# PSUM bank allocation and step order of the first layer's projection and global-maximum phase

A Trainium2 kernel in raw Bass, reviewed for correctness before it was run.

## The reference

~~~python
import numpy as np
import jax
import jax.numpy as jnp
def _softmax(x, axis=-1):
    return jax.nn.softmax(x, axis=axis)
def _gelu(x):
    return jax.nn.gelu(x, approximate=True)
def _silu(x):
    return jax.nn.silu(x)
def _sigmoid(x):
    return jax.nn.sigmoid(x)
def _layernorm(x, axis=-1, eps=1e-5):
    m = jnp.mean(x, axis=axis, keepdims=True)
    v = jnp.var(x, axis=axis, keepdims=True)
    return (x - m) / jnp.sqrt(v + eps)
def _scatter_add(tgt, idx, src, axis=0):
    return tgt.at[idx].add(src)
def _segment_sum(src, seg, n):
    return jax.ops.segment_sum(src, seg, n)
kernel_name = 'mk_conv_seq_d2_conv_nchw256_6929dd'
def setup_inputs(seed: int = 0):
    np.random.seed(seed)
    _w = jnp.asarray
    def _rec_inputs():
        import jax
        import jax.numpy as jnp
        _gk = jax.random.key(seed)
        x = -0.0002928 + 1 * jax.random.normal(jax.random.fold_in(_gk, 1), (4, 256, 64, 64), jnp.float32)
        return x
    x = _rec_inputs()
    def _L0_conv_setup():
        import jax, jax.numpy as jnp
        import numpy as np
        B, C, H, W = (4, 256, 64, 64)
        C4 = C // 4
        def _conv1x1(x, w, b):
            return jnp.einsum('bchw,oc->bohw', x, w) + b[None, :, None, None]
        key = jax.random.key(seed)
        ks = jax.random.split(key, 10)
        s_in = 1.0 / np.sqrt(C)
        s_mid = 1.0 / np.sqrt(C4)
        return {'x': jax.random.normal(ks[0], (B, C, H, W), dtype=jnp.float32), 'Wq': jax.random.normal(ks[1], (C4, C), dtype=jnp.float32) * s_in, 'bq': jax.random.normal(ks[2], (C4,), dtype=jnp.float32) * s_in, 'Wk': jax.random.normal(ks[3], (C4, C), dtype=jnp.float32) * s_in, 'bk': jax.random.normal(ks[4], (C4,), dtype=jnp.float32) * s_in, 'Wv': jax.random.normal(ks[5], (C4, C), dtype=jnp.float32) * s_in, 'bv': jax.random.normal(ks[6], (C4,), dtype=jnp.float32) * s_in, 'Wo': jax.random.normal(ks[7], (C, C4), dtype=jnp.float32) * s_mid, 'bo': jax.random.normal(ks[8], (C,), dtype=jnp.float32) * s_mid, 'gamma': jnp.full((1,), 0.5, dtype=jnp.float32)}
    _L0_conv_all = _L0_conv_setup()
    _L0_conv_in = {k: v for k, v in _L0_conv_all.items() if k in ('Wq', 'bq', 'Wk', 'bk', 'Wv', 'bv', 'Wo', 'bo', 'gamma', )}
    del _L0_conv_all
    def _L1_conv_setup():
        import jax, jax.numpy as jnp
        import numpy as np
        B, C, H, W = (4, 256, 64, 64)
        D = C // 8
        key = jax.random.key(seed)
        ks = jax.random.split(key, 8)
        s = 0.02
        return {'x': jax.random.normal(ks[0], (B, C, H, W), dtype=jnp.float32), 'Wq': jax.random.normal(ks[1], (D, C), dtype=jnp.float32) * s, 'bq': jax.random.normal(ks[2], (D,), dtype=jnp.float32) * s, 'Wk': jax.random.normal(ks[3], (D, C), dtype=jnp.float32) * s, 'bk': jax.random.normal(ks[4], (D,), dtype=jnp.float32) * s, 'Wv': jax.random.normal(ks[5], (C, C), dtype=jnp.float32) * s, 'bv': jax.random.normal(ks[6], (C,), dtype=jnp.float32) * s, 'gamma': jax.random.normal(ks[7], (1,), dtype=jnp.float32)}
    _L1_conv_all = _L1_conv_setup()
    _L1_conv_in = {k: v for k, v in _L1_conv_all.items() if k in ('Wq', 'bq', 'Wk', 'bk', 'Wv', 'bv', 'gamma', )}
    del _L1_conv_all
    return {
        "x": x,
        "L0_conv_Wq": _L0_conv_in["Wq"],
        "L0_conv_bq": _L0_conv_in["bq"],
        "L0_conv_Wk": _L0_conv_in["Wk"],
        "L0_conv_bk": _L0_conv_in["bk"],
        "L0_conv_Wv": _L0_conv_in["Wv"],
        "L0_conv_bv": _L0_conv_in["bv"],
        "L0_conv_Wo": _L0_conv_in["Wo"],
        "L0_conv_bo": _L0_conv_in["bo"],
        "L0_conv_gamma": _L0_conv_in["gamma"],
        "L1_conv_Wq": _L1_conv_in["Wq"],
        "L1_conv_bq": _L1_conv_in["bq"],
        "L1_conv_Wk": _L1_conv_in["Wk"],
        "L1_conv_bk": _L1_conv_in["bk"],
        "L1_conv_Wv": _L1_conv_in["Wv"],
        "L1_conv_bv": _L1_conv_in["bv"],
        "L1_conv_gamma": _L1_conv_in["gamma"],
    }
def reference(x, L0_conv_Wq, L0_conv_bq, L0_conv_Wk, L0_conv_bk, L0_conv_Wv, L0_conv_bv, L0_conv_Wo, L0_conv_bo, L0_conv_gamma, L1_conv_Wq, L1_conv_bq, L1_conv_Wk, L1_conv_bk, L1_conv_Wv, L1_conv_bv, L1_conv_gamma):
    import jax
    import jax.numpy as jnp
    def _L0_conv_ref(x, Wq, bq, Wk, bk, Wv, bv, Wo, bo, gamma):
        import jax, jax.numpy as jnp
        import numpy as np
        B, C, H, W = (4, 256, 64, 64)
        C4 = C // 4
        def _conv1x1(x, w, b):
            return jnp.einsum('bchw,oc->bohw', x, w) + b[None, :, None, None]
        b, c, h, w = x.shape
        hw = h * w
        q = _conv1x1(x, Wq, bq).reshape(b, -1, hw)
        k = _conv1x1(x, Wk, bk).reshape(b, -1, hw)
        v = _conv1x1(x, Wv, bv).reshape(b, -1, hw)
        energy = jnp.einsum('bcn,bcm->bnm', q, k)
        att = jax.nn.softmax(energy.reshape(b, hw * hw), axis=-1).reshape(b, hw, hw)
        out = jnp.einsum('bcm,bmn->bcn', v, att).reshape(b, -1, h, w)
        out = _conv1x1(out, Wo, bo)
        return gamma[0] * out + x
    def _L1_conv_ref(x, Wq, bq, Wk, bk, Wv, bv, gamma):
        import jax, jax.numpy as jnp
        import numpy as np
        B, C, H, W = (4, 256, 64, 64)
        D = C // 8
        b, c, h, w = x.shape
        n = h * w
        xf = x.reshape(b, c, n)
        q = jnp.einsum('dc,bcn->bdn', Wq, xf) + bq[None, :, None]
        k = jnp.einsum('dc,bcn->bdn', Wk, xf) + bk[None, :, None]
        v = jnp.einsum('ec,bcn->ben', Wv, xf) + bv[None, :, None]
        energy = jnp.einsum('bdi,bdj->bij', q, k)
        attention = jax.nn.softmax(energy, axis=-1)
        out = jnp.einsum('bcj,bij->bci', v, attention)
        out = out.reshape(b, c, h, w)
        return gamma[0] * out + x
    def _gn(v, G=32, eps=1e-5):
        B_, C_, H_, W_ = v.shape
        g = v.reshape(B_, G, C_ // G, H_, W_)
        m = jnp.mean(g, axis=(2, 3, 4), keepdims=True)
        s = jnp.var(g, axis=(2, 3, 4), keepdims=True)
        return ((g - m) / jnp.sqrt(s + eps)).reshape(v.shape)
    def _ln_c(v, eps=1e-6):
        m = jnp.mean(v, axis=1, keepdims=True)
        s = jnp.var(v, axis=1, keepdims=True)
        return (v - m) / jnp.sqrt(s + eps)
    def _ln_t(v, eps=1e-5):
        m = jnp.mean(v, axis=-1, keepdims=True)
        s = jnp.var(v, axis=-1, keepdims=True)
        return (v - m) / jnp.sqrt(s + eps)
    def _to_tokens(v):
        B_, C_, H_, W_ = v.shape
        return v.reshape(B_, C_, H_ * W_).transpose(0, 2, 1)
    def _from_tokens(t, like):
        B_, C_, H_, W_ = like.shape
        return t.transpose(0, 2, 1).reshape(B_, C_, H_, W_)
    x = _L0_conv_ref(x, L0_conv_Wq, L0_conv_bq, L0_conv_Wk, L0_conv_bk, L0_conv_Wv, L0_conv_bv, L0_conv_Wo, L0_conv_bo, L0_conv_gamma)
    x = _L1_conv_ref(x, L1_conv_Wq, L1_conv_bq, L1_conv_Wk, L1_conv_bk, L1_conv_Wv, L1_conv_bv, L1_conv_gamma)
    return x
_drawn_inputs = setup_inputs
def setup_inputs(seed=0):
    import zlib
    import numpy as np
    out = dict(_drawn_inputs(seed))
    spreads = {}
    factors = {'L0_conv_Wq': 8.0,
     'L0_conv_bq': 8.0,
     'L0_conv_Wk': 8.0,
     'L0_conv_bk': 8.0,
     'L0_conv_Wv': 7.669,
     'L0_conv_bv': 8.0,
     'L0_conv_Wo': 8.0,
     'L1_conv_Wq': 8.0,
     'L1_conv_bq': 8.0,
     'L1_conv_Wk': 8.0,
     'L1_conv_bk': 64.0,
     'L1_conv_Wv': 8.0,
     'L1_conv_bv': 64.0}
    for name, (base, spread) in spreads.items():
        noise = np.random.default_rng([zlib.crc32(name.encode()), seed]).standard_normal(out[name].shape)
        drawn = base * np.exp(spread * noise) if base else spread * noise
        out[name] = jnp.asarray(drawn.astype(out[name].dtype))
    for name, factor in factors.items():
        out[name] = (out[name] * factor).astype(out[name].dtype)
    return out
~~~

## The kernel before

This version passed the check below.

~~~python
import concourse.bass as bass
from concourse import mybir
from contextlib import ExitStack
F32 = mybir.dt.float32
F32R = mybir.dt.float32r
ALU = mybir.AluOpType
ACT = mybir.ActivationFunctionType
AX = mybir.AxisListType
P = 128
BATCH, C, N = 4, 256, 4096
CT = C // P
D0, D1 = C // 4, C // 8
NT = N // P
BANK = 512
NC = N // BANK
TPC = BANK // P
WIDE = 1024
WIDES = N // WIDE
TPW = WIDE // P
CPW = WIDE // BANK
MTILES = NT * WIDES
def order_of_maxima():
    def quarters(part):
        return [("project", n, i) for n in range(part * CPW, (part + 1) * CPW) for i in range(4)]
    steps = quarters(0) + [("low", n) for n in range(CPW)]
    count = 0
    for p in range(WIDES):
        tiles = [(t, p) for t in range((p + 1) * TPW)]
        tiles += [(t, q) for q in range(p) for t in range(p * TPW, (p + 1) * TPW)]
        todo = quarters(p + 1) if p + 1 < WIDES else []
        every = max(1, (len(tiles) - 2) // len(todo)) if todo else 0
        behind = []
        for i, (t, q) in enumerate(tiles):
            steps.append(("max", count, t, q))
            count += 1
            for due in [d for d in behind if d[1] <= i]:
                steps.append(("low", due[0]))
                behind.remove(due)
            for _ in range(2 if p == 0 else 1):
                if todo and i % every == 0:
                    step = todo.pop(0)
                    steps.append(step)
                    if step[2] == 3:
                        behind.append((step[1], i + 2))
        steps += todo + [("low", d[0]) for d in behind]
    return steps
E0W = 1024
E0CH = N // E0W
STEPS0 = E0CH * NT
PAIRS = NT // 2
STEPS1 = NC * PAIRS
K1 = 3 * D1
K1R = K1 + 2
SLOTS = 4
LAG0 = 3
EBUF = 3
UNITS = TPC * NC
UNIT_AT = {2: range(0, 2)} | {u: range(2 + 3 * (u - 3), 2 + 3 * (u - 2)) for u in range(3, 13)}
ROWS_AT = 14
BQK0, BQK1, BO0, BV1, G0, G1, NPC = 0, 1, 2, 4, 6, 7, 8
def build(nc, x, wqk0, wv0, wo0, bv0, wqk1, wv1, percol, ident_d, out):
    ctx = ExitStack()
    with ctx:
        def sb(name, shape, dt):
            return ctx.enter_context(nc.sbuf_tensor(name, shape, dt))
        def sem(name):
            return ctx.enter_context(nc.semaphore(name))
        xs = sb("xs", [P, CT, N], F32)
        qs = sb("qs", [P, N], F32R)
        ks = sb("ks", [P, N], F32R)
        vs = sb("vs", [P, NT * 2 * C], F32R)
        v0 = vs[:, 0:NT * 2 * D0].rearrange("p (t h c) -> p t h c", t=NT, h=2)
        k0lo = vs[0:D0, N:2 * N]
        v1 = vs[:, :].rearrange("p (t h c) -> p t h c", t=NT, h=2)
        att = sb("att", [P, N], F32)
        zacc = att[:, 0:2 * BANK]
        raw = att[:, 2 * BANK:4 * BANK].rearrange("p (h n) -> p h n", h=CT)
        prob = sb("prob", [P, SLOTS, E0W], F32)
        phi = sb("phi", [P, SLOTS, E0W], F32R)
        plo = sb("plo", [P, SLOTS, E0W], F32R)
        vtmp = prob[:, 0:2, 0:TPC * D0]
        wqk0s = sb("wqk0s", [P, CT, 2 * D0], F32)
        wv0s = sb("wv0s", [P, CT, D0], F32)
        wo0s = sb("wo0s", [P, C], F32)
        bv0s = sb("bv0s", [1, D0], F32)
        wqk1s = sb("wqk1s", [P, CT, 2 * D1], F32)
        wv1s = sb("wv1s", [P, CT, C], F32)
        pc = sb("pc", [P, NPC], F32)
        ident = sb("ident", [P, P], F32)
        gbo = sb("gbo", [P, CT], F32)
        gbv = sb("gbv", [P, CT], F32)
        ones = sb("ones", [P, P], F32)
        zeros = sb("zeros", [P, 2 * BANK], F32)
        rmax = sb("rmax", [P, MTILES], F32)
        sums = sb("sums", [P, STEPS0], F32)
        gmax = sb("gmax", [P, 1], F32)
        gmax_all = sb("gmax_all", [P, 1], F32)
        neg_max = sb("neg_max", [P, 1], F32)
        psum0 = sb("psum0", [P, 1], F32)
        psum0_all = sb("psum0_all", [P, 1], F32)
        rsum0 = sb("rsum0", [P, 1], F32)
        gscale0 = sb("gscale0", [P, 1], F32)
        unit_max = sb("unit_max", [P, TPC, NC], F32)
        row_max = sb("row_max", [P, TPC], F32)
        neg_rows = sb("neg_rows", [P, TPC, 2], F32R)
        qnext = sb("qnext", [K1, BANK], F32R)
        rz = sb("rz", [P, TPC], F32)
        rzg = sb("rzg", [P, TPC], F32)
        ps = ctx.enter_context(nc.psum_tensor("ps", [P, 8, BANK], F32))
        x_loaded = [sem(f"x_loaded{n}") for n in range(NC)]
        w_loaded = sem("w_loaded")
        consts_set = sem("consts_set")
        passed = sem("passed")
        out_stored = sem("out_stored")
        p0_qk = sem("p0_qk")
        p0_v = sem("p0_v")
        p0_hi = sem("p0_hi")
        p0_lo = sem("p0_lo")
        p0_vhi = sem("p0_vhi")
        p0_vlo = sem("p0_vlo")
        m_energy = sem("m_energy")
        m_free = sem("m_free")
        gmax_full = sem("gmax_full")
        neg_set = sem("neg_set")
        x_biased = sem("x_biased")
        s0_energy = sem("s0_energy")
        s0_exp = sem("s0_exp")
        s0_hi = sem("s0_hi")
        s0_lo = sem("s0_lo")
        s0_av = sem("s0_av")
        s0_out = sem("s0_out")
        sum_part = sem("sum_part")
        sum_full = sem("sum_full")
        rsum_set = sem("rsum_set")
        scale_set = sem("scale_set")
        wo_done = sem("wo_done")
        x1_ready = sem("x1_ready")
        p1_qk = sem("p1_qk")
        p1_v = sem("p1_v")
        p1_hi = sem("p1_hi")
        p1_vhi = sem("p1_vhi")
        p1_lo = sem("p1_lo")
        p1_vlo = sem("p1_vlo")
        ones_set = sem("ones_set")
        unit_energy = sem("unit_energy")
        unit_free = sem("unit_free")
        qnext_set = sem("qnext_set")
        rows_max = sem("rows_max")
        rows_hi = sem("rows_hi")
        rows_lo = sem("rows_lo")
        rows_t = sem("rows_t")
        rows_in = sem("rows_in")
        s1_energy = sem("s1_energy")
        s1_exp = sem("s1_exp")
        s1_lo = sem("s1_lo")
        s1_sum = sem("s1_sum")
        s1_av = sem("s1_av")
        s1_out = sem("s1_out")
        z_part = sem("z_part")
        z_recip = sem("z_recip")
        z_scale = sem("z_scale")
        z_rows = sem("z_rows")
        y_scaled = sem("y_scaled")
        y_ready = sem("y_ready")
        def cols(n, w=BANK):
            return bass.ds(n * w, w)
        def settled(engine):
            engine.sem_inc(passed, 1)
        ORDER0 = order_of_maxima()
        block = ctx.enter_context(nc.Block())
        @block.sync
        def _(sp):
            sp.dma_start(xs[:, :, 0:BANK], x[0, :, :, 0:BANK]).then_inc(x_loaded[0], 16)
            for dst, src in ((wqk0s, wqk0), (wv0s, wv0), (wo0s, wo0), (bv0s, bv0), (wqk1s, wqk1),
                             (wv1s, wv1), (pc, percol), (ident, ident_d)):
                sp.dma_start(dst[:], src).then_inc(w_loaded, 16)
            for n in range(1, NC):
                sp.dma_start(xs[:, :, n * BANK:(n + 1) * BANK],
                             x[0, :, :, n * BANK:(n + 1) * BANK]).then_inc(x_loaded[n], 16)
            with sp.Fori(0, BATCH - 1) as b:
                for n in range(NC):
                    c = slice(n * BANK, (n + 1) * BANK)
                    sp.wait_ge(y_ready, b * NC + (n + 2))
                    sp.dma_start(out[bass.ds(b, 1), :, :, c], xs[:, :, c]).then_inc(out_stored, 16)
                    sp.wait_ge(out_stored, b * (16 * NC) + 16 * (n + 1))
                    sp.dma_start(xs[:, :, c], x[bass.ds(b + 1, 1), :, :, c]).then_inc(x_loaded[n], 16)
            for n in range(NC):
                c = slice(n * BANK, (n + 1) * BANK)
                sp.wait_ge(y_ready, (BATCH - 1) * NC + n + 2)
                sp.dma_start(out[BATCH - 1, :, :, c], xs[:, :, c]).then_inc(out_stored, 16)
            sp.wait_ge(out_stored, 16 * NC * BATCH)
        @block.tensor
        def _(pe):
            mm = nc.tensor.matmul
            def project(dst, w, n):
                for c in range(CT):
                    last = mm(dst, w[:, c, :], xs[:, c, n * BANK:(n + 1) * BANK], start=c == 0, stop=c == CT - 1)
                return last
            def energy0(dst, t, n0):
                for k in range(2):
                    mm(dst[:, k, :], qs[:, t * P:(t + 1) * P], ks[:, bass.ds(n0 + k * BANK, BANK)],
                       start=True, stop=False)
                for k in range(2):
                    last = mm(dst[:, k, :], qs[0:D0, t * P:(t + 1) * P],
                              k0lo[:, bass.ds(n0 + k * BANK, BANK)], start=False, stop=True)
                return last
            pe.wait_ge(consts_set, 2)
            pe.wait_ge(w_loaded, 16 * 8)
            pe.sem_inc(s0_av, SLOTS)
            pe.sem_inc(s1_av, SLOTS)
            pe.sem_inc(z_part, 1)
            with pe.Fori(0, BATCH) as b:
                pe.wait_ge(y_ready, b * NC + 1)
                def project0(n, quarter):
                    c = slice(n * BANK, (n + 1) * BANK)
                    if quarter == 0:
                        pe.wait_ge(x_loaded[n], b * 16 + 16)
                        if n >= 2:
                            pe.wait_ge(p0_lo, b * NC + (n - 1))
                    if quarter < CT:
                        last = mm(ps[:, n % 2, :], wqk0s[:, quarter, :], xs[:, quarter, c],
                                  start=quarter == 0, stop=quarter == CT - 1)
                        if quarter == CT - 1:
                            last.then_inc(p0_qk, 1)
                        return
                    if quarter == CT and n >= 2:
                        pe.wait_ge(p0_vhi, b * (2 * NC) + (2 * n - 2))
                    for t in range(TPC // 2 * (quarter - CT), TPC // 2 * (quarter - CT + 1)):
                        dst = ps[:, 2 + n % 2, t * D0:(t + 1) * D0]
                        for k in range(CT):
                            m = (n * TPC + t) * P
                            mm(dst, xs[:, k, m:m + P], wv0s[:, k, :], start=k == 0, stop=False)
                        last = mm(dst, ones[0:1, :], bv0s[:], start=False, stop=True)
                    if quarter == 3:
                        last.then_inc(p0_v, 1)
                parts = -1
                for what, *at in ORDER0:
                    if what == "project":
                        project0(*at)
                    elif what == "max":
                        k, t, q = at
                        if max(t // TPW, q) > parts:
                            parts = max(t // TPW, q)
                            pe.wait_ge(p0_lo, b * NC + CPW * (parts + 1))
                        pe.wait_ge(m_free, b * (MTILES + 1) + (k + 1))
                        s = 4 + 2 * (k % 2)
                        energy0(ps[:, s:s + 2, :], t, q * WIDE).then_inc(m_energy, 1)
                pe.wait_ge(p0_vhi, b * (2 * NC) + 2 * NC)
                pe.wait_ge(m_free, b * (MTILES + 1) + (MTILES + 2))
                pe.wait_ge(p0_vlo, b * NC + NC)
                def energies0(t, h):
                    energy0(ps[:, 2 * (t % EBUF):2 * (t % EBUF) + 2, :], t, h * E0W).then_inc(s0_energy, 1)
                def attend0(t, h):
                    pe.wait_ge(s0_lo, b * STEPS0 + h * NT + (t + 1 + SLOTS))
                    if t == 0:
                        pe.wait_ge(s0_out, b * E0CH + h + 1)
                    for part in (phi, plo):
                        for k in range(E0W // BANK):
                            last = mm(ps[:, 6 + k, :], v0[:, t, :, :].rearrange("p h c -> p (h c)"),
                                      part[:, t % SLOTS, k * BANK:(k + 1) * BANK],
                                      start=t == 0 and part is phi, stop=t == NT - 1 and part is plo)
                    last.then_inc(s0_av, 1)
                def chunk0(h, final):
                    for t in range(NT):
                        ahead = t + LAG0
                        if ahead < NT or not final:
                            tile = ahead % NT
                            before = ahead - EBUF if ahead < NT else (NT - 1 - (NT - 1 - tile) % EBUF)
                            pe.wait_ge(s0_exp, b * STEPS0 + h * NT + (before + 1))
                            energies0(tile, h + 1 if ahead >= NT else h)
                        attend0(t, h)
                for t in range(LAG0):
                    energies0(t, 0)
                with pe.Fori(0, E0CH - 1) as h:
                    chunk0(h, False)
                chunk0(E0CH - 1, True)
                pe.wait_ge(s0_out, b * E0CH + (E0CH + 1))
                def project_out(n):
                    for k in range(CT):
                        last = mm(ps[:, k, :], wo0s[:, k * P:(k + 1) * P], att[:, n * BANK:(n + 1) * BANK],
                                  start=True, stop=True)
                    last.then_inc(wo_done, 1)
                def unit(k, chunk, weights, bank):
                    pe.wait_ge(unit_free, b * (NC * UNITS) + chunk * UNITS + (k + 1))
                    i, j = divmod(k, NC)
                    mm(ps[:, bank + k % 2, :], weights(i), ks[0:K1, j * BANK:(j + 1) * BANK],
                       start=True, stop=True).then_inc(unit_energy, 1)
                def first_unit(i, j):
                    pe.wait_ge(unit_free, b * (NC * UNITS) + (j * TPC + i + 1))
                    mm(ps[:, 2 + i % 2, :], qs[0:K1, i * P:(i + 1) * P], ks[0:K1, j * BANK:(j + 1) * BANK],
                       start=True, stop=True).then_inc(unit_energy, 1)
                project_out(0)
                for n in range(NC):
                    pe.wait_ge(x1_ready, b * NC + (n + 1))
                    if n >= 2:
                        pe.wait_ge(p1_lo, b * NC + (n - 1))
                    project(ps[0:2 * D1, 4 + n % 2, :], wqk1s, n).then_inc(p1_qk, 1)
                    if n + 1 < NC:
                        project_out(n + 1)
                    if n >= 1:
                        pe.wait_ge(p1_vlo, b * NC + n)
                    for t in range(TPC):
                        for k in range(CT):
                            m = (n * TPC + t) * P
                            last = mm(ps[:, 6 + t // 2, (t % 2) * C:(t % 2 + 1) * C], xs[:, k, m:m + P],
                                      wv1s[:, k, :], start=k == 0, stop=k == CT - 1)
                        if t == TPC - 1:
                            last.then_inc(p1_v, 1)
                        if n >= 1:
                            if t == 0:
                                pe.wait_ge(p1_lo, b * NC + n)
                            first_unit(t, n - 1)
                pe.wait_ge(p1_lo, b * NC + NC)
                for i in range(TPC):
                    first_unit(i, NC - 1)
                def turn_rows(n):
                    pe.wait_ge(rows_lo, b * NC + n + 1)
                    for q in range(TPC):
                        last = mm(ps[0:2, 7, q * P:(q + 1) * P], neg_rows[:, q, :].bitcast(F32), ident[:],
                                  start=True, stop=True)
                    last.then_inc(rows_t, 1)
                def energies1(u, n):
                    for j in range(2):
                        t = 2 * u + j
                        last = mm(ps[:, 2 * (u % 2) + j, :], ks[0:K1R, t * P:(t + 1) * P],
                                  qs[0:K1R, cols(n)], start=True, stop=True)
                    last.then_inc(s1_energy, 1)
                def chunk1(n, final):
                    for u in range(PAIRS):
                        if u == ROWS_AT and not final:
                            turn_rows(n + 1)
                        if u + 1 < PAIRS or not final:
                            pe.wait_ge(s1_exp, b * (2 * STEPS1) + n * (2 * PAIRS) + (2 * u + 2))
                            if u + 1 == PAIRS:
                                pe.wait_ge(rows_in, b * NC + n + 2)
                            energies1((u + 1) % PAIRS, n + 1 if u + 1 == PAIRS else n)
                        if u == PAIRS - 1:
                            pe.wait_ge(s1_sum, b * STEPS1 + n * PAIRS + (PAIRS + SLOTS))
                            for q in range(TPC):
                                for j in range(2):
                                    last = mm(ps[:, 6, q:q + 1],
                                              zacc[:, j * BANK + q * P:j * BANK + (q + 1) * P], ones[:, 0:1],
                                              start=j == 0, stop=j == 1)
                            last.then_inc(z_part, 1)
                        units = [] if final else list(UNIT_AT.get(u, ()))
                        if units and u == min(UNIT_AT):
                            pe.wait_ge(qnext_set, b * (NC - 1) + n + 1)
                            pe.wait_ge(y_scaled, b * NC + n + 1)
                        pe.wait_ge(s1_exp, b * (2 * STEPS1) + n * (2 * PAIRS) + (2 * u + 2 + 2))
                        if u == 0:
                            pe.wait_ge(s1_out, b * NC + n + 1)
                        for part, lo in ((phi, 0), (phi, 1), (plo, 0)):
                            if part is plo:
                                pe.wait_ge(s1_lo, b * STEPS1 + n * PAIRS + (u + 1 + SLOTS))
                            for j in range(2):
                                for k in range(CT):
                                    last = mm(ps[:, 4 + k, :], v1[:, 2 * u + j, lo, k * P:(k + 1) * P],
                                              part[:, u % SLOTS, j * BANK:(j + 1) * BANK],
                                              start=u == 0 and j == 0 and part is phi and lo == 0,
                                              stop=u == PAIRS - 1 and j == 1 and part is plo)
                            if part is plo:
                                last.then_inc(s1_av, 1)
                            if units:
                                unit(units.pop(0), n + 1, lambda i: qnext[:, i * P:(i + 1) * P], 6)
                    pe.wait_ge(z_scale, b * NC + n + 1)
                    for q in range(TPC):
                        last = mm(ps[:, 7, q * P:(q + 1) * P], rzg[:, q:q + 1].to_broadcast([P, P]), ident[:],
                                  start=True, stop=True)
                    last.then_inc(z_rows, 1)
                pe.wait_ge(p1_vlo, b * NC + NC)
                turn_rows(0)
                pe.wait_ge(rows_in, b * NC + 1)
                pe.wait_ge(ones_set, b + 1)
                energies1(0, 0)
                with pe.Fori(0, NC - 1) as n:
                    chunk1(n, False)
                chunk1(NC - 1, True)
        @block.scalar
        def _(act):
            act.sem_inc(s1_exp, 2)
            act.sem_inc(s0_out, 1)
            act.sem_inc(s1_out, 1)
            act.wait_ge(w_loaded, 16 * 8)
            with act.Fori(0, BATCH) as b:
                for n in range(NC):
                    c = slice(n * BANK, (n + 1) * BANK)
                    s = n % 2
                    act.wait_ge(p0_qk, b * NC + (n + 1))
                    nc.scalar.activation(qs[0:D0, c], ps[0:D0, s, :], ACT.Identity,
                                         bias=pc[0:D0, BQK0:BQK0 + 1])
                    for half in (0, D0):
                        last = nc.scalar.activation(ks[half:half + D0, c], ps[D0:P, s, :], ACT.Identity,
                                                    bias=pc[D0:P, BQK0:BQK0 + 1])
                    last.then_inc(p0_hi, 1)
                    act.wait_ge(p0_v, b * NC + (n + 1))
                    if n >= 2:
                        act.wait_ge(p0_vlo, b * NC + (n - 1))
                    nc.scalar.copy(vtmp[:, s, :], ps[:, 2 + s, 0:TPC * D0]).then_inc(p0_vhi, 1)
                    nc.scalar.copy(v0[:, n * TPC:(n + 1) * TPC, 0, :],
                                   ps[:, 2 + s, 0:TPC * D0].rearrange("p (t c) -> p t c", c=D0)).then_inc(p0_vhi, 1)
                act.wait_ge(p0_v, b * NC + NC)
                act.wait_ge(consts_set, 4)
                for k in range(CT):
                    nc.scalar.activation(xs[:, k, :], xs[:, k, :], ACT.Identity,
                                         bias=gbo[:, k:k + 1]).then_inc(x_biased, 1)
                act.wait_ge(gmax_full, b + 1)
                nc.scalar.mul(neg_max[:], gmax_all[:], -1.0).then_inc(neg_set, 1)
                act.wait_ge(neg_set, b + 1)
                def exp0(t, h):
                    act.wait_ge(s0_energy, b * STEPS0 + h * NT + (t + 1))
                    act.wait_ge(s0_lo, b * STEPS0 + h * NT + (t + 1))
                    s = 2 * (t % NT % EBUF)
                    nc.scalar.activation(prob[:, t % SLOTS, :].rearrange("p (k n) -> p k n", k=2),
                                         ps[:, s:s + 2, :], ACT.Exp, bias=neg_max[:],
                                         accum_out=sums[:, bass.ds(h * NT + t, 1)]).then_inc(s0_exp, 1)
                def move_out0(h):
                    act.wait_ge(s0_av, b * STEPS0 + h * NT + (NT + SLOTS))
                    nc.scalar.copy(att[:, bass.ds(h * E0W, E0W)].rearrange("p (k n) -> p k n", k=2),
                                   ps[:, 6:8, :]).then_inc(s0_out, 1)
                for t in range(LAG0):
                    exp0(t, 0)
                with act.Fori(0, E0CH - 1) as h:
                    for t in range(LAG0, NT + LAG0):
                        exp0(t, h)
                    move_out0(h)
                for t in range(LAG0, NT):
                    exp0(t, E0CH - 1)
                move_out0(E0CH - 1)
                for n in range(NC):
                    c = slice(n * BANK, (n + 1) * BANK)
                    act.wait_ge(p1_qk, b * NC + (n + 1))
                    for dst, rows, src in ((qs, 0, 0), (qs, 2, 0), (ks, 0, 1), (ks, 1, 1)):
                        last = nc.scalar.activation(dst[rows * D1:(rows + 1) * D1, c],
                                                    ps[src * D1:(src + 1) * D1, 4 + n % 2, :], ACT.Identity,
                                                    bias=pc[src * D1:(src + 1) * D1, BQK1:BQK1 + 1])
                    last.then_inc(p1_hi, 1)
                    act.wait_ge(p1_v, b * NC + (n + 1))
                    nc.scalar.copy(v1[:, n * TPC:(n + 1) * TPC, 0, :],
                                   ps[:, 6:8, :].rearrange("p k (t c) -> p (k t) c", c=C)).then_inc(p1_vhi, 1)
                def insert_rows(n):
                    act.wait_ge(rows_t, b * NC + n + 1)
                    nc.scalar.copy(qs[K1:K1R, cols(n)], ps[0:2, 7, :]).then_inc(rows_in, 1)
                def exp1(u, n):
                    act.wait_ge(s1_energy, b * STEPS1 + n * PAIRS + (u + 1))
                    act.wait_ge(s1_lo, b * STEPS1 + n * PAIRS + (u + 1))
                    act.wait_ge(s1_sum, b * STEPS1 + n * PAIRS + (u + 1))
                    s = 2 * (u % 2)
                    nc.scalar.activation(prob[:, u % SLOTS, :].rearrange("p (k n) -> p k n", k=2),
                                         ps[:, s:s + 2, :], ACT.Exp).then_inc(s1_exp, 1)
                    act.wait_ge(s1_av, b * STEPS1 + n * PAIRS + (u + 1))
                    nc.scalar.activation(phi[:, u % SLOTS, :].rearrange("p (k n) -> p k n", k=2),
                                         ps[:, s:s + 2, :], ACT.Exp).then_inc(s1_exp, 1)
                def chunk1(n, final):
                    for u in range(PAIRS):
                        if u + 1 < PAIRS or not final:
                            exp1(u + 1, n)
                        if u == ROWS_AT and not final:
                            insert_rows(n + 1)
                    act.wait_ge(s1_av, b * STEPS1 + n * PAIRS + (PAIRS + SLOTS))
                    nc.scalar.copy(raw, ps[:, 4:6, :]).then_inc(s1_out, 1)
                insert_rows(0)
                exp1(0, 0)
                with act.Fori(0, NC - 1) as n:
                    chunk1(n, False)
                chunk1(NC - 1, True)
        @block.gpsimd
        def _(pool):
            pool.wait_ge(consts_set, 1)
            pool.sem_inc(s1_sum, SLOTS)
            with pool.Fori(0, BATCH) as b:
                for n in range(NC):
                    pool.wait_ge(p0_vhi, b * (2 * NC) + (2 * n + 2))
                    nc.gpsimd.tensor_tensor(v0[:, n * TPC:(n + 1) * TPC, 1, :],
                                            vtmp[:, n % 2, :].rearrange("p (t c) -> p t c", c=D0),
                                            v0[:, n * TPC:(n + 1) * TPC, 0, :].bitcast(F32),
                                            ALU.subtract).then_inc(p0_vlo, 1)
                pool.wait_ge(m_free, b * (MTILES + 1) + (MTILES + 3))
                settled(pool)
                nc.gpsimd.partition_all_reduce(gmax_all[:], gmax[:], P,
                                               bass.bass_isa.ReduceOp.max).then_inc(gmax_full, 1)
                with pool.Fori(0, E0CH) as h:
                    for t in range(NT):
                        pool.wait_ge(s0_exp, b * STEPS0 + h * NT + (t + 1))
                        pool.wait_ge(s0_av, b * STEPS0 + h * NT + (t + 1))
                        settled(pool)
                        nc.gpsimd.tensor_scalar(phi[:, t % SLOTS, :], prob[:, t % SLOTS, :], 1.0, 0.0,
                                                ALU.mult, ALU.add).then_inc(s0_hi, 1)
                pool.wait_ge(sum_part, b + 1)
                settled(pool)
                nc.gpsimd.partition_all_reduce(psum0_all[:], psum0[:], P,
                                               bass.bass_isa.ReduceOp.add).then_inc(sum_full, 1)
                pool.wait_ge(s0_av, b * STEPS0 + (STEPS0 + SLOTS))
                pool.wait_ge(sum_full, b + 1)
                settled(pool)
                nc.gpsimd.memset(ks[K1:K1R, :].bitcast(F32), 1.0).then_inc(ones_set, 1)
                with pool.Fori(0, NC) as n:
                    pool.wait_ge(z_part, b * NC + (n + 1))
                    for u in range(PAIRS):
                        pool.wait_ge(s1_exp, b * (2 * STEPS1) + n * (2 * PAIRS) + (2 * u + 1 + 2))
                        if u >= 1:
                            pool.wait_ge(s1_sum, b * STEPS1 + n * PAIRS + (u + SLOTS))
                        nc.gpsimd.tensor_tensor(zacc, zacc if u else zeros[:], prob[:, u % SLOTS, :],
                                                ALU.add).then_inc(s1_sum, 1)
        @block.vector
        def _(dve):
            nc.vector.memset(zeros[:], 0.0).then_inc(consts_set, 1)
            nc.vector.memset(ones[:], 1.0).then_inc(consts_set, 1)
            dve.sem_inc(m_free, 2)
            dve.sem_inc(s0_lo, SLOTS)
            dve.sem_inc(s1_lo, SLOTS)
            dve.sem_inc(unit_free, 2)
            dve.sem_inc(y_scaled, 1)
            dve.sem_inc(y_ready, 1)
            dve.wait_ge(w_loaded, 16 * 8)
            nc.vector.tensor_scalar(gbo[:], pc[:, BO0:BO0 + CT], pc[:, G0:G0 + 1], None,
                                    ALU.mult).then_inc(consts_set, 1)
            nc.vector.tensor_scalar(gbv[:], pc[:, BV1:BV1 + CT], pc[:, G1:G1 + 1], None,
                                    ALU.mult).then_inc(consts_set, 1)
            with dve.Fori(0, BATCH) as b:
                def low(out, src, bias, hi):
                    return nc.vector.scalar_tensor_tensor(out=out, in0=src, scalar=bias, in1=hi.bitcast(F32),
                                                          op0=ALU.add, op1=ALU.subtract)
                for what, *at in ORDER0:
                    if what == "low":
                        [n] = at
                        c = slice(n * BANK, (n + 1) * BANK)
                        dve.wait_ge(p0_hi, b * NC + (n + 1))
                        low(qs[D0:P, c], ps[0:D0, n % 2, :], pc[0:D0, BQK0:BQK0 + 1], qs[0:D0, c])
                        low(k0lo[:, c], ps[D0:P, n % 2, :], pc[D0:P, BQK0:BQK0 + 1],
                            ks[D0:P, c]).then_inc(p0_lo, 1)
                    elif what == "max":
                        k = at[0]
                        dve.wait_ge(m_energy, b * MTILES + (k + 1))
                        s = 4 + 2 * (k % 2)
                        nc.vector.tensor_reduce(rmax[:, k:k + 1], ps[:, s:s + 2, :], AX.XY,
                                                ALU.max).then_inc(m_free, 1)
                dve.wait_ge(m_free, b * (MTILES + 1) + (MTILES + 2))
                nc.vector.tensor_reduce(gmax[:], rmax[:], AX.X, ALU.max).then_inc(m_free, 1)
                with dve.Fori(0, E0CH) as h:
                    for t in range(NT):
                        dve.wait_ge(s0_hi, b * STEPS0 + h * NT + (t + 1))
                        nc.vector.tensor_tensor(plo[:, t % SLOTS, :], prob[:, t % SLOTS, :],
                                                phi[:, t % SLOTS, :].bitcast(F32),
                                                ALU.subtract).then_inc(s0_lo, 1)
                dve.wait_ge(s0_exp, b * STEPS0 + STEPS0)
                nc.vector.tensor_reduce(psum0[:], sums[:], AX.X, ALU.add).then_inc(sum_part, 1)
                dve.wait_ge(sum_full, b + 1)
                nc.vector.reciprocal(rsum0[:], psum0_all[:]).then_inc(rsum_set, 1)
                dve.wait_ge(rsum_set, b + 1)
                nc.vector.tensor_scalar(gscale0[:], rsum0[:], pc[:, G0:G0 + 1], None,
                                        ALU.mult).then_inc(scale_set, 1)
                dve.wait_ge(scale_set, b + 1)
                dve.wait_ge(x_biased, b * CT + CT)
                def input1(n):
                    c = slice(n * BANK, (n + 1) * BANK)
                    dve.wait_ge(wo_done, b * NC + (n + 1))
                    nc.vector.scalar_tensor_tensor(out=xs[:, :, c], in0=ps[:, 0:2, :], scalar=gscale0[:],
                                                   in1=xs[:, :, c], op0=ALU.mult, op1=ALU.add).then_inc(x1_ready, 1)
                def reduce_unit(k, chunk, i, j, bank):
                    dve.wait_ge(unit_energy, b * (NC * UNITS) + chunk * UNITS + (k + 1))
                    nc.vector.tensor_reduce(unit_max[:, i, j:j + 1], ps[:, bank + k % 2, :], AX.X,
                                            ALU.max).then_inc(unit_free, 1)
                input1(0)
                for n in range(NC):
                    c = slice(n * BANK, (n + 1) * BANK)
                    dve.wait_ge(p1_hi, b * NC + (n + 1))
                    low(qs[D1:2 * D1, c], ps[0:D1, 4 + n % 2, :], pc[0:D1, BQK1:BQK1 + 1], qs[0:D1, c])
                    low(ks[2 * D1:K1, c], ps[D1:2 * D1, 4 + n % 2, :], pc[D1:2 * D1, BQK1:BQK1 + 1],
                        ks[D1:2 * D1, c]).then_inc(p1_lo, 1)
                    if n + 1 < NC:
                        input1(n + 1)
                    if n >= 1:
                        for i in range(TPC):
                            reduce_unit((n - 1) * TPC + i, 0, i, n - 1, 2)
                    dve.wait_ge(p1_vhi, b * NC + (n + 1))
                    nc.vector.tensor_tensor(v1[:, n * TPC:(n + 1) * TPC, 1, :],
                                            ps[:, 6:8, :].rearrange("p k (t c) -> p (k t) c", c=C),
                                            v1[:, n * TPC:(n + 1) * TPC, 0, :].bitcast(F32),
                                            ALU.subtract).then_inc(p1_vlo, 1)
                for i in range(TPC):
                    reduce_unit((NC - 1) * TPC + i, 0, i, NC - 1, 2)
                def split_rows(n):
                    dve.wait_ge(unit_free, b * (NC * UNITS) + n * UNITS + (UNITS + 2))
                    nc.vector.tensor_reduce(row_max[:], unit_max[:], AX.X, ALU.max).then_inc(rows_max, 1)
                    dve.wait_ge(rows_max, b * NC + n + 1)
                    nc.vector.tensor_scalar(neg_rows[:, :, 0], row_max[:], -1.0, None,
                                            ALU.mult).then_inc(rows_hi, 1)
                    dve.wait_ge(rows_hi, b * NC + n + 1)
                    nc.vector.scalar_tensor_tensor(out=neg_rows[:, :, 1], in0=row_max[:], scalar=-1.0,
                                                   in1=neg_rows[:, :, 0].bitcast(F32), op0=ALU.mult,
                                                   op1=ALU.subtract).then_inc(rows_lo, 1)
                def low1(u, n):
                    dve.wait_ge(s1_exp, b * (2 * STEPS1) + n * (2 * PAIRS) + (2 * u + 2 + 2))
                    nc.vector.tensor_tensor(plo[:, u % SLOTS, :], prob[:, u % SLOTS, :],
                                            phi[:, u % SLOTS, :].bitcast(F32),
                                            ALU.subtract).then_inc(s1_lo, 1)
                def chunk1(n, final):
                    if not final:
                        nc.vector.tensor_copy(qnext[:], qs[0:K1, cols(n + 1)]).then_inc(qnext_set, 1)
                    for u in range(PAIRS):
                        if u == PAIRS - 1:
                            dve.wait_ge(z_part, b * NC + n + 2)
                            nc.vector.reciprocal(rz[:], ps[:, 6, 0:TPC]).then_inc(z_recip, 1)
                            dve.wait_ge(z_recip, b * NC + n + 1)
                            nc.vector.tensor_scalar(rzg[:], rz[:], pc[:, G1:G1 + 1], None,
                                                    ALU.mult).then_inc(z_scale, 1)
                        units = [] if final else list(UNIT_AT.get(u, ()))
                        for k in units[:2]:
                            reduce_unit(k, n + 1, *divmod(k, NC), 6)
                        if u + 1 < PAIRS or not final:
                            low1(u + 1, n)
                        for k in units[2:]:
                            reduce_unit(k, n + 1, *divmod(k, NC), 6)
                        if units and u == max(UNIT_AT):
                            split_rows(n + 1)
                    dve.wait_ge(z_rows, b * NC + n + 1)
                    dve.wait_ge(s1_out, b * NC + n + 2)
                    for k in range(CT):
                        last = nc.vector.tensor_tensor(raw[:, k, :], ps[:, 7, :], raw[:, k, :], ALU.mult)
                    last.then_inc(y_scaled, 1)
                    dve.wait_ge(y_scaled, b * NC + n + 2)
                    for k in range(CT):
                        last = nc.vector.scalar_tensor_tensor(out=xs[:, k, cols(n)], in0=raw[:, k, :],
                                                              scalar=gbv[:, k:k + 1], in1=xs[:, k, cols(n)],
                                                              op0=ALU.add, op1=ALU.add)
                    last.then_inc(y_ready, 1)
                split_rows(0)
                low1(0, 0)
                with dve.Fori(0, NC - 1) as n:
                    chunk1(n, False)
                chunk1(NC - 1, True)
def kernel(x, L0_conv_Wq, L0_conv_bq, L0_conv_Wk, L0_conv_bk, L0_conv_Wv, L0_conv_bv, L0_conv_Wo,
           L0_conv_bo, L0_conv_gamma, L1_conv_Wq, L1_conv_bq, L1_conv_Wk, L1_conv_bk, L1_conv_Wv,
           L1_conv_bv, L1_conv_gamma):
    import numpy as np
    import concourse.bacc as bacc
    from concourse import mybir as mb
    from concourse.bass_utils import run_bass_kernel_spmd
    def channels(w):
        return np.ascontiguousarray(np.asarray(w).T.reshape(CT, P, -1).transpose(1, 0, 2))
    f = np.float32
    a = {n: np.asarray(v) for n, v in locals().items() if n.startswith("L") or n == "x"}
    wq0, wk0 = a["L0_conv_Wq"], a["L0_conv_Wk"]
    wq1, wk1 = a["L1_conv_Wq"], a["L1_conv_Wk"]
    percol = np.zeros((P, NPC), f)
    percol[:, BQK0] = np.concatenate([a["L0_conv_bq"], a["L0_conv_bk"]])
    percol[0:2 * D1, BQK1] = np.concatenate([a["L1_conv_bq"], a["L1_conv_bk"]])
    percol[:, BO0:BO0 + CT] = a["L0_conv_bo"].reshape(CT, P).T
    percol[:, BV1:BV1 + CT] = a["L1_conv_bv"].reshape(CT, P).T
    percol[:, G0] = a["L0_conv_gamma"][0]
    percol[:, G1] = a["L1_conv_gamma"][0]
    arrays = {
        "x_in": np.ascontiguousarray(a["x"].reshape(BATCH, CT, P, N).transpose(0, 2, 1, 3)),
        "w_qk0": channels(np.concatenate([wq0, wk0])),
        "w_v0": channels(a["L0_conv_Wv"]),
        "w_o0": np.ascontiguousarray(np.concatenate([a["L0_conv_Wo"].T] * 2)),
        "b_v0": np.ascontiguousarray(a["L0_conv_bv"].reshape(1, D0)),
        "w_qk1": channels(np.concatenate([wq1, wk1])),
        "w_v1": channels(a["L1_conv_Wv"]),
        "per_col": percol,
        "identity": np.eye(P, dtype=f),
    }
    nc = bacc.Bacc("TRN2", target_bir_lowering=False, num_devices=1)
    args = [nc.dram_tensor(n, v.shape, mb.dt.from_np(v.dtype), kind="ExternalInput").ap()
            for n, v in arrays.items()]
    y = nc.dram_tensor("y_out", (BATCH, P, CT, N), mb.dt.float32, kind="ExternalOutput").ap()
    build(nc, *args, y)
    r = run_bass_kernel_spmd(nc, [arrays], core_ids=[0])
    got = np.asarray(r.results[0]["y_out"])
    return np.ascontiguousarray(got.transpose(0, 2, 1, 3)).reshape(BATCH, C, 64, 64)
~~~

## The change

The global-maximum pass of layer 0 is limited by how far TensorE can run ahead of VectorE's `tensor_reduce`, so it moves from two two-bank energy buffers to three (`MBUF = 3`, banks 2 to 7). To free the banks, the q/k projection keeps one bank (0) and the v projection keeps one bank (1) instead of two each. The step order now places each chunk's "low" step before the next chunk's first projection quarter, and the waits on `p0_lo`, `p0_vhi` and `m_free` are shifted to match the new depths.

~~~diff
--- before.py
+++ after.py
@@ -18,12 +18,17 @@
 WIDES = N // WIDE
 TPW = WIDE // P
 CPW = WIDE // BANK
 MTILES = NT * WIDES
+MBUF = 3
 def order_of_maxima():
     def quarters(part):
         return [("project", n, i) for n in range(part * CPW, (part + 1) * CPW) for i in range(4)]
-    steps = quarters(0) + [("low", n) for n in range(CPW)]
+    steps = []
+    for step in quarters(0):
+        steps.append(step)
+        if step[2] == 3:
+            steps.append(("low", step[1]))
     count = 0
     for p in range(WIDES):
         tiles = [(t, p) for t in range((p + 1) * TPW)]
         tiles += [(t, q) for q in range(p) for t in range(p * TPW, (p + 1) * TPW)]
@@ -38,8 +43,11 @@
                 behind.remove(due)
             for _ in range(2 if p == 0 else 1):
                 if todo and i % every == 0:
                     step = todo.pop(0)
+                    if step[2] == 0:
+                        steps += [("low", d[0]) for d in behind]
+                        behind = []
                     steps.append(step)
                     if step[2] == 3:
                         behind.append((step[1], i + 2))
         steps += todo + [("low", d[0]) for d in behind]
@@ -214,20 +222,20 @@
                 def project0(n, quarter):
                     c = slice(n * BANK, (n + 1) * BANK)
                     if quarter == 0:
                         pe.wait_ge(x_loaded[n], b * 16 + 16)
-                        if n >= 2:
-                            pe.wait_ge(p0_lo, b * NC + (n - 1))
+                        if n >= 1:
+                            pe.wait_ge(p0_lo, b * NC + n)
                     if quarter < CT:
-                        last = mm(ps[:, n % 2, :], wqk0s[:, quarter, :], xs[:, quarter, c],
+                        last = mm(ps[:, 0, :], wqk0s[:, quarter, :], xs[:, quarter, c],
                                   start=quarter == 0, stop=quarter == CT - 1)
                         if quarter == CT - 1:
                             last.then_inc(p0_qk, 1)
                         return
-                    if quarter == CT and n >= 2:
-                        pe.wait_ge(p0_vhi, b * (2 * NC) + (2 * n - 2))
+                    if quarter == CT and n >= 1:
+                        pe.wait_ge(p0_vhi, b * (2 * NC) + 2 * n)
                     for t in range(TPC // 2 * (quarter - CT), TPC // 2 * (quarter - CT + 1)):
-                        dst = ps[:, 2 + n % 2, t * D0:(t + 1) * D0]
+                        dst = ps[:, 1, t * D0:(t + 1) * D0]
                         for k in range(CT):
                             m = (n * TPC + t) * P
                             mm(dst, xs[:, k, m:m + P], wv0s[:, k, :], start=k == 0, stop=False)
                         last = mm(dst, ones[0:1, :], bv0s[:], start=False, stop=True)
@@ -242,12 +250,12 @@
                         if max(t // TPW, q) > parts:
                             parts = max(t // TPW, q)
                             pe.wait_ge(p0_lo, b * NC + CPW * (parts + 1))
                         pe.wait_ge(m_free, b * (MTILES + 1) + (k + 1))
-                        s = 4 + 2 * (k % 2)
+                        s = 2 + 2 * (k % MBUF)
                         energy0(ps[:, s:s + 2, :], t, q * WIDE).then_inc(m_energy, 1)
                 pe.wait_ge(p0_vhi, b * (2 * NC) + 2 * NC)
-                pe.wait_ge(m_free, b * (MTILES + 1) + (MTILES + 2))
+                pe.wait_ge(m_free, b * (MTILES + 1) + (MTILES + MBUF))
                 pe.wait_ge(p0_vlo, b * NC + NC)
                 def energies0(t, h):
                     energy0(ps[:, 2 * (t % EBUF):2 * (t % EBUF) + 2, :], t, h * E0W).then_inc(s0_energy, 1)
                 def attend0(t, h):
@@ -385,20 +393,20 @@
                 for n in range(NC):
                     c = slice(n * BANK, (n + 1) * BANK)
                     s = n % 2
                     act.wait_ge(p0_qk, b * NC + (n + 1))
-                    nc.scalar.activation(qs[0:D0, c], ps[0:D0, s, :], ACT.Identity,
+                    nc.scalar.activation(qs[0:D0, c], ps[0:D0, 0, :], ACT.Identity,
                                          bias=pc[0:D0, BQK0:BQK0 + 1])
                     for half in (0, D0):
-                        last = nc.scalar.activation(ks[half:half + D0, c], ps[D0:P, s, :], ACT.Identity,
+                        last = nc.scalar.activation(ks[half:half + D0, c], ps[D0:P, 0, :], ACT.Identity,
                                                     bias=pc[D0:P, BQK0:BQK0 + 1])
                     last.then_inc(p0_hi, 1)
                     act.wait_ge(p0_v, b * NC + (n + 1))
                     if n >= 2:
                         act.wait_ge(p0_vlo, b * NC + (n - 1))
-                    nc.scalar.copy(vtmp[:, s, :], ps[:, 2 + s, 0:TPC * D0]).then_inc(p0_vhi, 1)
+                    nc.scalar.copy(vtmp[:, s, :], ps[:, 1, 0:TPC * D0]).then_inc(p0_vhi, 1)
                     nc.scalar.copy(v0[:, n * TPC:(n + 1) * TPC, 0, :],
-                                   ps[:, 2 + s, 0:TPC * D0].rearrange("p (t c) -> p t c", c=D0)).then_inc(p0_vhi, 1)
+                                   ps[:, 1, 0:TPC * D0].rearrange("p (t c) -> p t c", c=D0)).then_inc(p0_vhi, 1)
                 act.wait_ge(p0_v, b * NC + NC)
                 act.wait_ge(consts_set, 4)
                 for k in range(CT):
                     nc.scalar.activation(xs[:, k, :], xs[:, k, :], ACT.Identity,
@@ -473,9 +481,9 @@
                     nc.gpsimd.tensor_tensor(v0[:, n * TPC:(n + 1) * TPC, 1, :],
                                             vtmp[:, n % 2, :].rearrange("p (t c) -> p t c", c=D0),
                                             v0[:, n * TPC:(n + 1) * TPC, 0, :].bitcast(F32),
                                             ALU.subtract).then_inc(p0_vlo, 1)
-                pool.wait_ge(m_free, b * (MTILES + 1) + (MTILES + 3))
+                pool.wait_ge(m_free, b * (MTILES + 1) + (MTILES + MBUF + 1))
                 settled(pool)
                 nc.gpsimd.partition_all_reduce(gmax_all[:], gmax[:], P,
                                                bass.bass_isa.ReduceOp.max).then_inc(gmax_full, 1)
                 with pool.Fori(0, E0CH) as h:
@@ -504,9 +512,9 @@
         @block.vector
         def _(dve):
             nc.vector.memset(zeros[:], 0.0).then_inc(consts_set, 1)
             nc.vector.memset(ones[:], 1.0).then_inc(consts_set, 1)
-            dve.sem_inc(m_free, 2)
+            dve.sem_inc(m_free, MBUF)
             dve.sem_inc(s0_lo, SLOTS)
             dve.sem_inc(s1_lo, SLOTS)
             dve.sem_inc(unit_free, 2)
             dve.sem_inc(y_scaled, 1)
@@ -524,18 +532,18 @@
                     if what == "low":
                         [n] = at
                         c = slice(n * BANK, (n + 1) * BANK)
                         dve.wait_ge(p0_hi, b * NC + (n + 1))
-                        low(qs[D0:P, c], ps[0:D0, n % 2, :], pc[0:D0, BQK0:BQK0 + 1], qs[0:D0, c])
-                        low(k0lo[:, c], ps[D0:P, n % 2, :], pc[D0:P, BQK0:BQK0 + 1],
+                        low(qs[D0:P, c], ps[0:D0, 0, :], pc[0:D0, BQK0:BQK0 + 1], qs[0:D0, c])
+                        low(k0lo[:, c], ps[D0:P, 0, :], pc[D0:P, BQK0:BQK0 + 1],
                             ks[D0:P, c]).then_inc(p0_lo, 1)
                     elif what == "max":
                         k = at[0]
                         dve.wait_ge(m_energy, b * MTILES + (k + 1))
-                        s = 4 + 2 * (k % 2)
+                        s = 2 + 2 * (k % MBUF)
                         nc.vector.tensor_reduce(rmax[:, k:k + 1], ps[:, s:s + 2, :], AX.XY,
                                                 ALU.max).then_inc(m_free, 1)
-                dve.wait_ge(m_free, b * (MTILES + 1) + (MTILES + 2))
+                dve.wait_ge(m_free, b * (MTILES + 1) + (MTILES + MBUF))
                 nc.vector.tensor_reduce(gmax[:], rmax[:], AX.X, ALU.max).then_inc(m_free, 1)
                 with dve.Fori(0, E0CH) as h:
                     for t in range(NT):
                         dve.wait_ge(s0_hi, b * STEPS0 + h * NT + (t + 1))
~~~

## The check

The check is the build for the chip, then a run in the instruction-level simulator with its race detector on. The run must end, and the outputs must be finite and agree with the reference within bounds. The ways it can end:

A. it passes
B. a data race: two accesses to the same memory (SBUF, PSUM or DRAM) that nothing orders, a PSUM bank conflict among them
C. a semaphore race: a wait that different increments can meet, or an increment or clear that is not ordered with a wait and can change what the wait sees
D. deadlock or hang: instructions wait on each other for ever, whether the build finds the cycle, the simulator stops, or the run times out
E. NaN or inf turns up in an output or on the way
F. wrong values: finite, but they differ from the reference by more than the check allows
G. a read of memory that was never written or still holds another tile's data, or an access out of bounds
H. the build refuses the kernel: no space, an operand or instruction that the hardware rules do not allow, or a check of the builder such as low-precision accumulation
I. the chip stops the program with an error

## The review, before the run

The largest risk is a cyclic wait. TensorE now needs `p0_lo` for chunk n-1 before `project(n, 0)`, while VectorE runs "low" steps and maxima in the order of one shared list.

**Step order.** The list was expanded by hand.
- The start is project 0, low 0, project 1, low 1.
- p=0 (8 tiles, `every` = 1, two steps per tile): chunk 2 ends at i=1 with its low due at 3. `project(3,0)` arrives at i=2, and the new flush puts low 2 ahead of it. Low 3 falls at i=5.
- p=1 (24 tiles, `every` = 2): chunk 4 ends at i=6. Low 4 is emitted at i=8, ahead of `project(5,0)` in the same iteration. Low 5 is at i=16.
- p=2 (40 tiles, `every` = 4): low 6 is at i=14, `project(7,0)` at i=16, low 7 at i=30.
- p=3 has 56 tiles and no projections.

There are eight lows, each emitted once, and 8+24+40+56 = 128 = `MTILES`. Every low n-1 precedes `project(n,0)`. The maxima ahead of that low have energies that TensorE has already issued, so no cycle forms there.

**ScalarE in the same chain.** Low n needs `p0_hi`, which needs `p0_qk` from quarter 1 of chunk n. It also needs ScalarE past the copies of chunk n-1, which wait on `p0_v` from quarter 3 of n-1 and on an older `p0_vlo`. All of these are issued earlier.

**Bank 0.** TensorE writes it in quarters 0 and 1. ScalarE reads it three times, then VectorE reads it twice after `p0_hi`. The rewrite waits on `pe.wait_ge(p0_lo, b * NC + n)`, which means lows 0 to n-1 of this batch are done. `p0_lo` follows `p0_hi`, so ScalarE's reads are covered too. ScalarE and VectorE never read the bank at the same time.

**Bank 1.** `pe.wait_ge(p0_vhi, b * (2 * NC) + 2 * n)` requires both copies of every chunk up to n-1. The four column groups in the bank run one after another, so a `start` never clears the bits of an open group. Energies issued between quarters go to other banks, so an open q/k accumulation survives them.

**Banks 2 to 7.** Both sides use `s = 2 + 2 * (k % MBUF)`, with top pair 6–7, which is in bounds. `m_free` starts at 3 and gains 129 per batch. Energy k waits for 129b+k+1. With three in credit this means k-2 maxima are done, so max k-3 has released the pair. TensorE's and VectorE's 129b+131 means all 128 maxima. GpSimd's 129b+132 includes the `gmax` reduction. No use of the old constants remains.

**Handover to the softmax pass.** `energies0` takes banks 0 to 5 and `attend0` takes 6 and 7. Before that TensorE has waited for `p0_lo` = 8b+8 (at `parts` = 3), `p0_vhi` = 16b+16, all maxima and `p0_vlo`. Every earlier reader is finished.

**Batch boundary.** `pe.wait_ge(y_ready, b * NC + 1)` covers all earlier outputs. That orders the last reads of banks 4 to 7. The final `s1_exp` wait in `chunk1` covers banks 0 to 3. Chunk 0 needs no wait of its own for bank 0 or bank 1.

**Operands of the energies.** The `parts` wait asks for lows up to chunk 2·parts+1, which covers the `qs`, `ks` and `k0lo` columns read. Lows 0 and 1 precede max 0, and lows 2 and 3 precede the p=1 tiles.

**Unchanged and safe.**
- `vtmp` is still double-buffered by `n % 2` under the `p0_vlo` wait.
- `xs` is biased in place only after the last `p0_v`.
- `rmax` keeps 128 columns.
- The arithmetic and the set of maxima are the same as before, so numerics do not move.
- SBUF allocation and instruction kinds do not change, so the build has nothing new to refuse.

The place that deserves the least trust is the flush at `if step[2] == 0`. Without it, VectorE would reach max 3 before low 2 while TensorE sat at `project(3,0)`, and the kernel would hang. The expansion above shows that the flush closes this.

Chances: A 95%, B 1.5%, C 0.5%, D 1.5%, E 0.2%, F 0.6%, G 0.3%, H 0.3%, I 0.1%.

Forecast: A

## The result

The version passed the check.

## An earlier try

An earlier version of this change deadlocked:

~~~text
DeadlockException: Deadlock detected!
simulate(): machine quiescent with 18 timeline(s) still parked — deadlock:
  core 0 I-330: parked on DeviceAcquire { device: Engine { engine: PE, component: WAIT_STAGE }, role: OTHER, parts: DeviceParts { mask: 65535, mode: 0 } }
  core 0 I-330: parked on SemWait { wait: SyncWait { sync_type: semaphore, id: 115, ant_name: Some("p0_lo"), wait_mode: sem_ge_reg, wait_value: None, wait_reg: Some("PE_tmp_327") }, receive_overhead_ns: 29 }
  core 0 I-331: parked on DeviceAcquire { device: Engine { engine: PE, component: WAIT_STAGE }, role: OTHER, parts: DeviceParts { mask: 65535, mode: 0 } }
  core 0 I-333: parked on DeviceAcquire { device: Engine { engine: PE, component: WAIT_STAGE }, role: OTHER, parts: DeviceParts { mask: 65535, mode: 0 } }
  core 0 I-3346: parked on SemWait { wait: SyncWait { sync_type: semaphore, id: 112, ant_name: Some("p0_qk"), wait_mode: sem_ge_reg, wait_value: None, wait_reg: Some("Activation_tmp_3343") }, receive_overhead_ns: 8 }
  core 0 I-3347: parked on DeviceAcquire { device: Engine { engine: Activation, component: WAIT_STAGE }, role: OTHER, parts: DeviceParts { mask: 65535, mode: 0 } }
[cut]
~~~

From that version to this one:

~~~diff
--- before.py
+++ after.py
@@ -23,7 +23,11 @@
 def order_of_maxima():
     def quarters(part):
         return [("project", n, i) for n in range(part * CPW, (part + 1) * CPW) for i in range(4)]
-    steps = quarters(0) + [("low", n) for n in range(CPW)]
+    steps = []
+    for step in quarters(0):
+        steps.append(step)
+        if step[2] == 3:
+            steps.append(("low", step[1]))
     count = 0
     for p in range(WIDES):
         tiles = [(t, p) for t in range((p + 1) * TPW)]
@@ -40,6 +44,9 @@
             for _ in range(2 if p == 0 else 1):
                 if todo and i % every == 0:
                     step = todo.pop(0)
+                    if step[2] == 0:
+                        steps += [("low", d[0]) for d in behind]
+                        behind = []
                     steps.append(step)
                     if step[2] == 3:
                         behind.append((step[1], i + 2))
~~~

## Which parts matter

Each of these was run through the same check:

- the change without its part at lines 226 to 249 (from `if quarter == CT and n >= 2:`) of the kernel before: read memory that it had not written, or went out of bounds ("RuntimeError: Attempt to read data for psum tensor ps (id: 1) accessed memory that's uninitialized")
- the change without its part at lines 389 to 400 (from `nc.scalar.activation(qs[0:D0, c], ps[0:D0, s, :], ACT.Identity,`) of the kernel before: read memory that it had not written, or went out of bounds ("RuntimeError: Attempt to read data for psum tensor ps (id: 1) accessed memory that's uninitialized")
- the change without its part at lines 477 to 508 (from `pool.wait_ge(m_free, b * (MTILES + 1) + (MTILES + 3))`) of the kernel before: deadlocked ("DeadlockException: Deadlock detected! / simulate(): machine quiescent with 7 timeline(s) still parked — deadlock: /   core 0 I-1315: parked on SemWait { wait: SyncWait { sync_type: semaphore, id: 119, ant_name: Some("m_free"), wait_mode: sem_ge_reg, wait_value: None, wait_reg: Some("PE_tmp_1312") }, receive_overhead_ns: 12 }")

## Why

**Step order.** `order_of_maxima` builds one list, but each engine takes only its own steps from it: TensorE takes "project" and "max", VectorE takes "low" and "max". Bank 0 now holds every q/k chunk, so `project(n, 0)` waits with `pe.wait_ge(p0_lo, b * NC + n)`, which means lows 0 to n-1 must be done. In the list, low n-1 must therefore not stand behind a maximum that comes after `project(n, 0)`, because TensorE has yet to feed that maximum.

The earlier try shows the slip. It had the new waits and banks but the old order. For p=0 there are 8 tiles, `every` is 1 and two steps follow each tile:
- i=0: max 0, then `project(2,0)` and `project(2,1)`.
- i=1: max 1, then `project(2,2)` and `project(2,3)`. Low 2 becomes due at i=3.
- i=2: max 2, then `project(3,0)`.
- i=3: max 3, then low 2.

In code order, TensorE's `project(3,0)` stands before its energy for max 3, and VectorE's max 3 stands before low 2. TensorE waits for low 2 from VectorE, and VectorE waits in max 3 for an energy that TensorE would issue later. The printed log agrees: PE is parked on `p0_lo` and ScalarE on `p0_qk`. VectorE's line is cut.

The flush under `if step[2] == 0:` puts low 2 right after max 2 and ahead of `project(3,0)`. The later pairs need no flush. Low 4 falls at i=8 of p=1, ahead of `project(5,0)` in the same pass, and low 6 at i=14 of p=2, with `project(7,0)` at i=16. The other hunk, which interleaves the first two lows with `quarters(0)`, alters neither engine's own sequence, because no maximum stands there. By the code, the flush alone cures the hang; that split was not run.

**Bank 1.** TensorE writes v there and ScalarE reads it twice. `pe.wait_ge(p0_vhi, b * (2 * NC) + 2 * n)` demands both copies of chunk n-1. Writer and reader must move together:
- With the part at 226 to 249 left out, TensorE put v of chunk 0 in bank 2 while ScalarE read bank 1.
- With the part at 389 to 400 left out, ScalarE read bank 2 while v lay in bank 1.

Both runs stopped on uninitialized `ps`. The message does not name the bank; these banks come from the code. The first part also holds TensorE's energy banks and its last `m_free` total, and the second also holds ScalarE's q/k reads, so neither run isolates the v bank.

**Banks 2 to 7.** Both sides use `s = 2 + 2 * (k % MBUF)`. With a credit of 3, the wait for k+1 in the first batch means that k-2 maxima are done, so max k-3 has released its pair. Each batch adds 129.

**Credit and totals.** The part at 477 to 508 holds `dve.sem_inc(m_free, MBUF)` and GpSimd's wait. With it left out, the credit stays 2 and 128 maxima bring the first batch to 130. TensorE's wait after its last energy asks for 131. VectorE's wait for 131 stands ahead of its `gmax` reduction, and only that reduction would make 131. VectorE thus waits on its own later instruction, and TensorE waits with it. The run deadlocked with PE parked on `m_free`.

**Handover to the softmax pass.** TensorE waits for `p0_lo` at 8b+8, `p0_vhi` at 16b+16, all maxima and `p0_vlo` before it reuses the banks.

**Not settled.** No run weakens the `p0_lo` or `p0_vhi` wait alone. By the code, a `p0_lo` wait still at n-1 would let TensorE overwrite bank 0 while chunk n-1 is being read (not run). No timing is shown, so the gain from a third buffer is open.

## On a chip

The pass does not show how the kernel runs on a chip, or whether three energy buffers make it faster there; nothing shown measures either. The PSUM page of the Trainium skill says that two engines on one bank and quadrant at the same time raise an error and corrupt data, so on a chip the reuse of banks 0 to 7 rests on the same semaphore waits in the code.

## The review in hindsight

The forecast was right. The deciding step was to expand the shared list by hand, p by p, and place every low n-1 against `project(n,0)`. That led to the one pair where the flush matters: "Without it, VectorE would reach max 3 before low 2 while TensorE sat at `project(3,0)`, and the kernel would hang." The earlier try deadlocked, with PE on `p0_lo`, as that sentence predicts.

The count for `m_free` (a credit of 3, 129 per batch, 131 and 132 at the end) covers the place where leaving out the credit hung. The review names the writer and readers of bank 0 and matches both sides of banks 2 to 7. For the v bank, where by the code the two uninitialized reads arise, it checks the wait and does not state that ScalarE's copies read the bank that TensorE writes.

There is another small gap. The review lists the interleaving of the first two chunks without saying that it leaves both engines' own sequences unchanged.

## What to carry to other kernels

When a buffer goes from two copies to one, the wait before chunk n's write must cover the release of chunk n-1 instead of chunk n-2. Expand the issue order of every engine and check that the step which frees the buffer does not stand behind work that the waiting engine has yet to issue. When a credit semaphore's depth changes, recount the initial credit and every absolute total on all engines: the run that left the credit and GpSimd's total at their old values hung. Move a bank's writer and all its readers together.
